# A change to a kernel

A Trainium2 kernel in raw Bass. Each change is traced through the code before it is run; then its result is given, and at the end why.

## The inputs

From the reference program:

~~~python
kernel_name = 'mk_perceiver_d1_seqx_r2_819b60'
~~~

The reference program's inputs, by name, type and shape:

~~~text
x: float32 [4, 128, 2048]
pos_BxS: int32 [4, 128]
ctx_1024: float32 [4, 2048, 512]
L0_xattn_attn_read_w: float32 [512, 3, 4]
L0_xattn_attn_read_g: float32 [1536]
L0_xattn_attn_read_b: float32 [1536]
L0_xattn_qkv_w: float32 [3, 512, 512]
L0_xattn_attn_wod_w: float32 [520, 512]
L0_xattn_attn_wab_w: float32 [112, 512]
L0_xattn_attn_wab_b: float32 [112]
L0_xattn_attn_du_w: float32 [512, 8]
L0_xattn_attn_du_b: float32 [512]
L0_xattn_mlp_read_w: float32 [512, 2, 4]
L0_xattn_mlp_read_g: float32 [1024]
L0_xattn_mlp_read_b: float32 [1024]
L0_xattn_mlp_wod_w: float32 [520, 2048]
L0_xattn_mlp_wab_w: float32 [112, 2048]
L0_xattn_mlp_wab_b: float32 [112]
L0_xattn_mlp_du_w: float32 [512, 8]
L0_xattn_mlp_du_b: float32 [512]
L0_attn_scales_q: float32 [16, 4096]
L0_attn_scales_k: float32 [16, 1024]
L0_attn_scales_v: float32 [16, 1024]
L0_attn_scales_o: float32 [32, 2048]
L0_attn_qw_q: int32 [2048, 4096]
L0_attn_qw_k: int32 [2048, 1024]
L0_attn_qw_v: int32 [2048, 1024]
L0_attn_qw_o: int32 [4096, 2048]
L0_ffn_base_w: float32 [2048, 2048]
L0_ffn_base_b: float32 [2048]
L0_ffn_A: float32 [64, 2048]
L0_ffn_B: float32 [16, 2048, 64]
L0_ffn_router_w: float32 [16, 2048]
~~~

## The kernel

This version passes the check below. Parts that the changes do not touch are left out, as marked.

~~~python
import numpy as np
import concourse.bass as bass
from concourse import mybir
from contextlib import ExitStack
F32 = mybir.dt.float32
F32R = mybir.dt.float32r
I32 = mybir.dt.int32
ALU = mybir.AluOpType
ACT = mybir.ActivationFunctionType
AXX = mybir.AxisListType.X
P = 128
B = 4
D = 2048
TOK = B * P
NT = 512
KD = D // P
# ... lines 17 to 22 left out
    def __init__(self, eng, sem, base=0):
        self.eng, self.sem, self.base, self.n = eng, sem, base, 0
# ... lines 25 to 29 left out
class Scope:
    def __init__(self, nc, ctx, prefix):
        self.nc, self.ctx, self.prefix, self.at, self.sems = nc, ctx, prefix, {}, []
        ctx.callback(self.end)
    def sb(self, name, shape, dt=F32):
        self.at[name] = -(-self.nc.sbuf_base // 32) * 32
        return self.ctx.enter_context(self.nc.sbuf_tensor(self.prefix + name, shape, dt))
    def over(self, host, row, name, shape, dt=F32):
        return self.nc.alloc_sbuf_tensor_at(self.prefix + name, shape, dt, offset=self.at[host] + row * 4 * NT)
    def banks(self):
        return [self.ctx.enter_context(self.nc.psum_tensor(f"{self.prefix}bank{i}", [P, NT], F32)) for i in range(8)]
    def sem(self, name):
        self.sems.append(self.nc.alloc_semaphore(name=self.prefix + name))
        return self.sems[-1]
# ... lines 44 to 53 left out
    def __init__(self, s, rows, ident):
        self.rows, self.ident = rows, ident
        self.XH = s.sb("XH", [P, KD, TOK], F32R)
        self.XL = s.sb("XL", [P, KD, TOK], F32R)
        self.turned = s.sem("x_turned")
        self.hi_done = s.sem("x_hi_done")
        self.lo_done = s.sem("x_lo_done")
# ... lines 61 to 85 left out
    def __init__(self, s, R, ident, rows):
        Turned.__init__(self, s, rows, ident)
        self.R = R
        self.stats = s.sb("ln_stats", [P, B, 4, 6])
        self.mv = s.sb("ln_mv", [P, B, 2])
        self.veps = s.sb("ln_veps", [P, B])
        self.rstd = s.sb("ln_rstd", [P, B])
        self.nhalf = s.sb("ln_nhalf", [P, 1])
        self.stats_done = s.sem("ln_stats_done")
        self.var_done = s.sem("ln_var_done")
        self.rstd_steps = s.sem("ln_rstd_steps")
        self.scaled = s.sem("ln_scaled")
# ... lines 98 to 135 left out
    def __init__(self, s, tiles, dram, scales=None):
        self.tiles, self.dram, self.scales = tiles, dram, scales
        self.raw = [s.sb(f"raw{n}", [P, GROUP, NT], I32 if scales is not None else F32) for n in range(RAW_SLOTS)]
        if scales is not None:
            self.scale = [s.sb(f"scale{n}", [P, GROUP * NT]) for n in range(SCALE_SLOTS)]
            self.scale_loaded = [s.sem(f"scale_loaded{n}") for n in range(SCALE_SLOTS)]
            self.scaled = s.sem("tile_scaled")
        self.WH = [s.sb(f"WH{n}", [P, NT], F32R) for n in range(PART_SLOTS)]
        self.WL = [s.sb(f"WL{n}", [P, NT], F32R) for n in range(PART_SLOTS)]
        self.raw_loaded = [s.sem(f"raw_loaded{n}") for n in range(RAW_SLOTS)]
        self.hi_done = s.sem("tile_hi_done")
        self.lo_done = s.sem("tile_lo_done")
        self.used = s.sem("tile_used")
# ... lines 149 to 176 left out
        eng.scalar_tensor_tensor(out=self.w(t), in0=self.raw[g][:, t % GROUP, :], scalar=-ZERO,
                                 in1=self.scale[g % SCALE_SLOTS][:, t % GROUP * NT:(t % GROUP + 1) * NT],
                                 op0=ALU.add, op1=ALU.mult).then_inc(self.scaled, 1)
# ... lines 180 to 197 left out
    def at_vector(self, eng, r, t):
        if not isinstance(r, int) or r * ROUND + t + LEAD + 1 < self.tiles:
            if self.scales is not None:
                self.dequantise(eng, r, t + LEAD + 1)
        if not isinstance(r, int) or r * ROUND + t + LEAD < self.tiles:
            self.low(eng, r, t + LEAD)
# ... lines 204 to 206 left out
    def at_scalar(self, eng, r, t):
        if not isinstance(r, int) or r * ROUND + t + LEAD < self.tiles:
            self.high(eng, r, t + LEAD)
    def product_features(self, eng, r, t, xh, xl, banks, first, last, free=None):
        eng.wait_ge(self.lo_done, r * ROUND + t + 1)
        wh, wl = self.WH[t % PART_SLOTS], self.WL[t % PART_SLOTS]
        for j, bank in enumerate(banks):
# ... lines 214 to 220 left out
    def product_tokens(self, eng, r, t, xh, xl, banks, first, last, free=None):
        eng.wait_ge(self.lo_done, r * ROUND + t + 1)
        wh, wl = self.WH[t % PART_SLOTS], self.WL[t % PART_SLOTS]
        for b, bank in enumerate(banks):
            if free:
                free(b)
            c = slice(b * P, (b + 1) * P)
            eng.matmul(bank[:, :], xh[:, c], wh[:, :], start=first, stop=False)
            eng.matmul(bank[:, :], xh[:, c], wl[:, :], start=False, stop=False)
            mm = eng.matmul(bank[:, :], xl[:, c], wh[:, :], start=False, stop=last)
        mm.then_inc(self.used, 1)
def grouped_query_attention(nc, R, ident, wstream, scales, rope, causal):
    NKV = 8
    REP = 4
    STEPS = NKV
    QT_TILES = KD
    O_TILES = REP * D // NT
    TILES = 4 * KD + STEPS * (QT_TILES + O_TILES)
# ... lines 239 to 241 left out
    with ExitStack() as ctx:
        s = Scope(nc, ctx, "g_")
        banks = s.banks()
        KT = s.sb("KT", [P, NKV, TOK])
        V = s.sb("V", [P, B, NKV * P])
        xn = [KT[:, 0:4, :].rearrange("p a n -> p (a n)"), KT[:, 4:8, :].rearrange("p a n -> p (a n)")]
        norm = Norm(s, R, ident, xn)
        st = Stream(s, TILES, wstream, scales)
        QT = s.sb("QT", [P, REP, TOK])
        turn = [s.sb(f"turn{n}", [P, TOK]) for n in range(2)]
        rt = s.sb("rope", [P, 2, P])
        mask = s.sb("mask", [P, P])
        Vcur = s.sb("Vcur", [P, B, P])
        S = s.sb("S", [P, B, P])
        E = s.sb("E", [P, B, P])
        PT = s.sb("PT", [P, TOK])
# ... lines 258 to 270 left out
        exp_done = s.sem("exp_done")
# ... lines 272 to 402 left out
            def copy_turned(i, j):
                h = (i - 1) * REP + j
                act.wait_ge(prob_turned, h + 1)
                if j:
                    act.wait_ge(pv_done, h)
                act.activation(PT[:, :], banks[5][:, :], ACT.Copy).then_inc(prob_copied, 1)
# ... lines 409 to 524 left out
XH_ = 512
C = 4
RH = 16
HS = XH_ // RH
AC = C - 1
PIECE = 4
# ... lines 531 to 533 left out
class Read:
    def __init__(self, s, st, outs, turned, Y, YH, YL, F, gamma, beta, ident):
        self.st, self.outs, self.XH, self.XL, self.Y = st, outs, turned.XH, turned.XL, Y
        self.YH, self.YL, self.F, self.gamma, self.beta, self.ident = YH, YL, F, gamma, beta, ident
# ... lines 538 to 548 left out
        self.turned = s.sem("y_turned")
# ... lines 550 to 553 left out
        st, tok = self.st, slice(b * P, (b + 1) * P)
# ... lines 555 to 599 left out
    def turn(self, eng, banks, n):
# ... lines 601 to 604 left out
        for b in range(B):
            mm = eng.transpose(banks[n % len(banks)][:, b * P:(b + 1) * P], self.Y[:, b, o, c * P:(c + 1) * P],
                               self.ident[:, :])
        mm.then_inc(self.turned, 1)
    def affine(self, eng, banks, n, first=1):
        eng.wait_ge(self.turned, max(n + 1, first))
        if n >= 2:
            eng.wait_ge(self.lo_done, n - 1)
        eng.activation(self.F[n % 2][:, :], banks[n % len(banks)][:, :], ACT.Identity, bias=self.beta[:, n:n + 1],
                       scale=self.gamma[:, n:n + 1]).then_inc(self.affine_done, 1)
        eng.wait_ge(self.affine_done, n + 1)
        eng.activation(self.YH[:, n, :], self.F[n % 2][:, :], ACT.Copy).then_inc(self.hi_done, 1)
    def low_part(self, eng, n):
        eng.wait_ge(self.hi_done, n + 1)
# ... lines 619 to 635 stand in the diff
        self.decay_log = s.sem("w_decay_log")
        self.delta_log = s.sem("w_delta_log")
        self.delta_done = s.sem("w_delta")
        self.coef_steps = s.sem("w_coef_steps")
        self.coef_done = s.sem("w_coef")
        self.arg_done = s.sem("w_arg")
        self.skip_done = s.sem("w_skip")
        self.a_done = s.sem("w_a")
# ... lines 644 to 678 stand in the diff
    def per_group(self, x):
        return x.unsqueeze(1).broadcast_to([P, HS, RH])
# ... lines 681 to 684 left out
    def pool(self, eng):
        for b in range(B):
            d = self.grouped(self.G[b][:, AC, :])
            eng.wait_ge(self.coef_done, b + 1)
            eng.wait_ge(self.delta_done, b + 1)
            for c in range(AC):
                last = eng.tensor_tensor(self.grouped(self.G[b][:, c, :]), d, self.of_channel(self.decay, b, c), ALU.mult)
            last.then_inc(self.arg_done, 1)
# ... lines 693 to 711 stand in the diff
        eng.wait_ge(self.coef_steps, 3 * b + 2)
        eng.reciprocal(self.cn[:, b, :], self.spl[:, b, :]).then_inc(self.coef_steps, 1)
        eng.wait_ge(self.coef_steps, 3 * b + 3)
        eng.scalar_tensor_tensor(out=self.cn[:, b, :], in0=self.cn[:, b, :], scalar=-1.0, in1=self.side[:, b, SIDE_B:P],
                                 op0=ALU.mult, op1=ALU.mult).then_inc(self.coef_done, 1)
    def channels(self, x, b):
        return x[:, b, :].rearrange("p (n c) -> p c n", c=C)
    def fold(self, eng, b):
        G = self.G[b]
        eng.wait_ge(self.a_done, b + 1)
        h = self.channels(self.H, b)[:, 0:AC, :]
        eng.tensor_tensor(h, h, G[:, 0:AC, :], ALU.mult).then_inc(self.folded, 1)
        eng.wait_ge(self.folded, b + 1)
        eng.wait_ge(self.coef_done, b + 1)
        for c in range(AC):
            last = eng.scalar_tensor_tensor(out=self.grouped(G[:, c, :]), in0=self.grouped(G[:, c, :]), scalar=-1.0,
                                            in1=self.of_channel(self.cn, b, c), op0=ALU.add, op1=ALU.mult)
# ... lines 729 to 759 stand in the diff
    HALF = HD // 2
    OUTS = 3
    TILES = KD // PIECE + OUTS * 4 + 4 + 1
    SCALE = 1.0 / float(np.sqrt(HD))
    QKV = KD // PIECE
    WOD = QKV + OUTS * 4
# ... lines 766 to 771 left out
    with ExitStack() as ctx:
        s = Scope(nc, ctx, "a_")
        banks = s.banks()
        norm = Norm(s, R, ident, [H[:, b, :] for b in range(B)])
        st = Stream(s, TILES, wstream)
        YH = norm.XH[:, 0:12, :]
        YL = norm.XL[:, 0:12, :]
        QT = s.over("XH", 12, "QT", [P, 4, TOK])
        KT = s.over("XL", 12, "KT", [P, 4, TOK])
        PT = s.over("XH", 0, "PT", [P, NH, P])
        OH = norm.XH[:, 4:8, :]
        OL = norm.XL[:, 4:8, :]
        Y = s.sb("Y", [P, B, OUTS, XH_])
        q_tok = Y[:, :, 0, :]
        k_tok = Y[:, :, 1, :]
        V = Y[:, :, 2, :]
        S = s.sb("S", [P, NH, P])
        F = [s.sb(f"F{n}", [P, TOK]) for n in range(2)]
# ... lines 790 to 798 left out
        mask = s.sb("mask", [P, P])
        nmax = s.sb("nmax", [P, NH])
# ... lines 801 to 812 stand in the diff
        sin_done = s.sem("sin_done")
# ... lines 814 to 822 left out
        exp_done = s.sem("exp_done")
# ... lines 824 to 827 left out
        o_done = s.sem("o_done")
        o_turned = s.sem("o_turned")
        o_high = s.sem("o_high")
        o_low = s.sem("o_low")
        block = ctx.enter_context(nc.Block())
        PROJ = QKV
        SIDE = WOD
        pieces4 = lambda ap: ap.rearrange("p (c t) -> p c t", c=4)
        @block.sync
        def _(sp):
# ... lines 838 to 844 stand in the diff
        @block.gpsimd
        def _(pool):
            norm.pool(pool)
            read.pool(pool)
            for n in range(2 * B):
                dst = (q_tok, k_tok)[n // B][:, n % B, :]
# ... lines 851 to 856 stand in the diff
                dve.wait_ge(x_loaded[b], 16)
# ... lines 858 to 874 left out
            link = Chain(dve, table_steps)
# ... lines 876 to 936 left out
            for b in range(B):
                dve.wait_ge(exp_done, 4 * (b + 1))
# ... lines 939 to 946 left out
                dve.tensor_tensor(O[:, :].rearrange("p (c r d) -> p c r d", c=4, r=4),
                                  banks[4][:, :].rearrange("p (c r d) -> p c r d", c=4, r=4),
                                  rinv[:, :].rearrange("p (r c) -> p c r", r=4).unsqueeze(3).broadcast_to([P, 4, 4, HD]),
                                  ALU.mult).then_inc(o_done, 1)
# ... lines 951 to 957 stand in the diff
            st.at_vector(dve, 0, SIDE + 2)
            write.fold(dve, B - 1)
            dve.wait_ge(st.used, TILES)
            write.update(dve, banks)
        @block.scalar
        def _(act):
            for b in range(2, B):
                act.dma_start(R[:, b, :], x[b, :, :]).then_inc(x_loaded[b], 16)
# ... lines 966 to 992 left out
            def exponents(b, r):
                n = 4 * b + r + 1
                act.wait_ge(max_done, n)
                if b and r == 0:
                    act.wait_ge(rinv_done, b)
                for h in range(4 * r, 4 * r + 4):
                    last = act.activation(S[:, h, :], S[:, h, :], ACT.Exp, bias=nmax[:, h:h + 1],
                                          accum_out=rsum[:, h:h + 1])
                last.then_inc(exp_done, 1)
            for r in range(4):
                exponents(0, r)
            for b in range(B):
                for r in range(4):
# ... lines 1006 to 1008 left out
                    act.activation(PT[:, 4 * r:4 * r + 4, :], banks[4 + r][:, :].rearrange("p (c q) -> p c q", c=4),
                                   ACT.Copy).then_inc(prob_copied, 1)
                if b + 1 < B:
                    exponents(b + 1, 0)
                    exponents(b + 1, 1)
                act.wait_ge(o_turned, b + 1)
# ... lines 1015 to 1024 stand in the diff
        def _(pe):
# ... lines 1026 to 1035 left out
            def project(o, use, free):
                for k in range(4):
                    pe.wait_ge(read.lo_done, 4 * o + k + 1)
                    st.product_tokens(pe, 0, PROJ + 4 * o + k, YH[:, 4 * o + k, :], YL[:, 4 * o + k, :], use, k == 0, k == 3,
                                      free if k == 0 else None)
# ... lines 1041 to 1047 left out
            for n in range(2 * B):
# ... lines 1049 to 1054 left out
                for c in range(4):
                    mm = pe.transpose(banks[4 + n % 4][:, c * P:(c + 1) * P], (q_tok, k_tok)[which][:, b, c * P:(c + 1) * P],
                                      ident[:, :])
                mm.then_inc(qk_turned, 1)
            def scores(b):
                pe.wait_ge(qk_copied, 2 * b + 2)
                t = slice(b * P, (b + 1) * P)
                for r in range(4):
# ... lines 1063 to 1065 left out
                    for c in range(4):
                        mm = pe.matmul(banks[r][:, c * P:(c + 1) * P], QT[f, c, t], KT[f, c, t], start=True, stop=True)
                    mm.then_inc(scores_done, 1)
            pe.wait_ge(v_read, B)
            scores(0)
            pe.wait_ge(qk_copied, 2 * B)
            for b in range(B):
# ... lines 1073 to 1079 stand in the diff
                if b + 1 < B:
                    scores(b + 1)
                pe.wait_ge(prob_copied, 4 * (b + 1))
                for c in range(4):
                    for r in range(4):
                        f = slice(HD * (4 * c + r), HD * (4 * c + r + 1))
                        mm = pe.matmul(banks[4][:, f], PT[:, 4 * r + c, :], V[:, b, f], start=True, stop=True)
                mm.then_inc(pv_done, 1)
                pe.wait_ge(o_done, b + 1)
                for c in range(4):
# ... lines 1090 to 1097 stand in the diff
def xattn_mlp(nc, R, H, ident, wstream, gamma_d, beta_d, side_bias_d, du_d):
    OUTS = 2
    M = 2048
    MB = M // NT
    GATE = KD // PIECE
    WOD = GATE + 8 * MB
    TILES = WOD + M // P + M // P // 4
    with ExitStack() as ctx:
        s = Scope(nc, ctx, "m_")
        banks = s.banks()
        turned = Turned(s, [H[:, b, :] for b in range(B)], ident)
        XH, XL = turned.XH, turned.XL
        gate = s.over("XH", 0, "gate", [P, M // P, TOK])
        st = Stream(s, TILES, wstream)
        YH = s.sb("YH", [P, 4 * OUTS, TOK], F32R)
        YL = s.sb("YL", [P, 4 * OUTS, TOK], F32R)
        Y = s.over("YH", 0, "Y", [P, B, OUTS, XH_])
        F = [s.sb(f"F{n}", [P, TOK]) for n in range(2)]
# ... lines 1116 to 1144 stand in the diff
        def _(dve):
            st.begin_vector(dve)
            turned.low_parts(dve, banks[0:4], 0)
# ... lines 1148 to 1166 left out
            def low_of_unit(m, c):
                dve.wait_ge(unit_high, 4 * m + c + 1)
                dve.tensor_tensor(piece(XL, m, c), F[c % 2][:, :], f32(piece(XH, m, c)), ALU.subtract).then_inc(unit_low, 1)
            def units_at(m, t):
# ... lines 1171 to 1174 left out
                if t == 4:
                    dve.wait_ge(unit_low, 4 * m + 4)
            for t in range(8):
                st.at_vector(dve, 0, GATE + t)
            with dve.Fori(1, MB) as m:
                for t in range(8):
                    st.at_vector(dve, m, GATE + t)
                    units_at(m - 1, t)
# ... lines 1183 to 1201 stand in the diff
            turned.high_parts(act, banks[0:4], 0)
            for t in range(2):
# ... lines 1204 to 1209 left out
            act.wait_ge(small_loaded, 64)
# ... lines 1211 to 1214 left out
            def silu(m, c):
                if c == 0:
                    act.wait_ge(st.used, m * ROUND + GATE + 4)
                act.activation(piece(gate, m, c), banks[c][:, :], ACT.Silu).then_inc(silu_done, 1)
            def high_of_unit(m, c):
                act.wait_ge(unit_done, 4 * m + c + 1)
                act.activation(piece(XH, m, c), F[c % 2][:, :], ACT.Copy).then_inc(unit_high, 1)
# ... lines 1222 to 1229 left out
            with act.Fori(1, MB) as m:
                block_of(m, False)
# ... lines 1232 to 1247 stand in the diff
            turned.turn(pe, banks[0:4], 1)
            for b in range(B):
                pe.wait_ge(turned.lo_done, 4 * (b + 1))
# ... lines 1251 to 1257 left out
            def block_of(m, first):
                for o in range(2):
# ... lines 1260 to 1264 left out
                    for k in range(4):
                        if first:
                            pe.wait_ge(read.lo_done, 4 * o + k + 1)
                        st.product_features(pe, m, GATE + 4 * o + k, YH[:, 4 * o + k, :], YL[:, 4 * o + k, :],
                                            banks[4 * o:4 * o + 4], k == 0, k == 3, free if k == 0 else None)
# ... lines 1270 to 1289 stand in the diff
    SCALING = 0.5
    AR = RANK + EXPERTS
    KE = EXPERTS * RANK // P
    NB = D // NT
    PER = KD + KE
    TILES = NB * PER
    BIG = 1024.0
    with ExitStack() as ctx:
        s = Scope(nc, ctx, "f_")
        banks = s.banks()
# ... lines 1300 to 1304 left out
        st = Stream(s, TILES, wstream)
        A = s.sb("A", [P, KD, AR])
        AH = s.sb("AH", [P, KD, AR], F32R)
# ... lines 1308 to 1313 stand in the diff
        key = s.sb("key", [P, B, EXPERTS])
        wt = s.sb("weights", [P, B, EXPERTS])
        small = s.sb("small", [P, 8, B])
        small_loaded = s.sem("small_loaded")
# ... lines 1318 to 1323 stand in the diff
        exp_done = s.sem("exp_done")
        rows_done = s.sem("rows_done")
        rows_turned = s.sem("rows_turned")
        rows_high = s.sem("rows_high")
        rows_low = s.sem("rows_low")
# ... lines 1329 to 1334 stand in the diff
        def _(sp):
            sp.dma_start(A[:, :, :], router).then_inc(small_loaded, 16)
            sp.dma_start(io[:, :], iota).then_inc(small_loaded, 16)
            sp.dma_start(bias_all[:, :], bias.broadcast_to([P, D])).then_inc(small_loaded, 16)
            st.loads(sp)
        @block.gpsimd
        def _(pool):
            norm.pool(pool)
            pool.wait_ge(small_loaded, 48)
            for b in range(B):
                pool.wait_ge(norm.scaled, b + 1)
                pool.tensor_tensor(R[:, b, :], R[:, b, :], bias_all[:, :], ALU.add).then_inc(bias_added, 1)
        @block.vector
        def _(dve):
            link = Chain(dve, steps)
            norm.vector(dve, banks)
# ... lines 1351 to 1360 stand in the diff
            dve.wait_ge(exp_done, 1)
            link(dve.tensor_reduce(small[:, 1, :], pr[:, :, :], AXX, ALU.add))
# ... lines 1363 to 1384 left out
            def rows(b):
                if b >= 2:
                    dve.wait_ge(rows_turned, 2 * (b - 1))
                dve.tensor_tensor(ET[b % 2].rearrange("p (e r) -> p e r", e=EXPERTS),
                                  wt[:, b, :].unsqueeze(2).broadcast_to([P, EXPERTS, RANK]),
                                  res[:, b, 0:RANK].unsqueeze(1).broadcast_to([P, EXPERTS, RANK]),
                                  ALU.mult).then_inc(rows_done, 1)
            def rows_low_parts(n):
                b, g = n // 2, n % 2
                dve.wait_ge(rows_high, n + 1)
                part = (slice(None), slice(4 * g, 4 * g + 4), slice(b * P, (b + 1) * P))
                dve.tensor_tensor(EL[part], banks[4 + n % 4][:, :].rearrange("p (c t) -> p c t", c=4), f32(EH[part]),
                                  ALU.subtract).then_inc(rows_low, 1)
            def add_output(r, t, n, b):
# ... lines 1399 to 1410 stand in the diff
            def block_of(n):
                for t in range(PER):
# ... lines 1413 to 1419 left out
        def _(act):
            norm.scalar(act, banks)
# ... lines 1422 to 1429 stand in the diff
                act.activation(EH[:, 4 * g:4 * g + 4, b * P:(b + 1) * P],
                               banks[4 + n % 4][:, :].rearrange("p (c t) -> p c t", c=4), ACT.Copy).then_inc(rows_high, 1)
            def store(n):
                act.wait_ge(out_added, (n + 1) * B)
                act.dma_start(out[:, :, bass.ds(n * NT, NT)].rearrange("b p d -> p b d"),
# ... lines 1435 to 1442 stand in the diff
                    if t == 4:
# ... lines 1444 to 1450 left out
        def _(pe):
            XH, XL = norm.XH, norm.XL
# ... lines 1453 to 1470 stand in the diff
                mm.then_inc(rows_turned, 1)
# ... lines 1472 to 1481 stand in the diff
            with pe.Fori(1, NB) as n:
                for t in range(PER):
                    products(n * ROUNDS, t, lambda b: pe.wait_ge(out_added, (n - 1) * B + b + 1))
def _tiles(w, k, n):
    t = w[k * P:(k + 1) * P, n * NT:(n + 1) * NT]
    return t if t.shape[1] == NT else np.pad(t, ((0, 0), (0, NT - t.shape[1])))
# ... lines 1488 to 1490 left out
def _read_tiles(w):
# ... lines 1492 to 1495 left out
    pieces = full.reshape(KD, P, P)
# ... lines 1497 to 1504 left out
def _side_tiles(wod, wab):
    w = _side(wod, wab)
    k = w.shape[0] // P
    return list(w.reshape(k // 4, 4, P, P).transpose(0, 2, 1, 3).reshape(k // 4, P, NT))
# ... lines 1509 to 1515 stand in the diff
    x = lambda name: np.asarray(i["L0_xattn_" + name])
    out = {"x": np.asarray(i["x"]), "pos": np.ascontiguousarray(np.asarray(i["pos_BxS"]).T)}
    wod = x("attn_wod_w")
    out["a_stream"] = _stream(_read_tiles(x("attn_read_w")) + [_tiles(x("qkv_w")[o].T, k, 0) for o in range(3) for k in range(4)]
                              + _side_tiles(wod, x("attn_wab_w")) + [_tiles(wod[:XH_].T, k, 0) for k in range(4)])
# ... lines 1521 to 1528 stand in the diff
        out[p + "_side_bias"] = _side_bias(x(q + "_wab_b"))
        out[p + "_du"] = np.concatenate([x(q + "_du_w").T, x(q + "_du_b")[None]], 0)
# ... lines 1531 to 1554 left out
def perceiver_layer(nc, t, out):
    with ExitStack() as ctx:
        R = ctx.enter_context(nc.sbuf_tensor("residual", [P, B, D], F32))
        ident = ctx.enter_context(nc.sbuf_tensor("identity", [P, P], F32))
# ... lines 1559 to 1564 left out
        with nc.sbuf_tensor("hidden", [P, B, D], F32) as H:
# ... lines 1566 to 1580 left out
~~~

## The check

Each version is built for the chip and then run in the instruction-level simulator with its race detector on. The run must end, and the outputs must be finite and agree with the reference within bounds. A version can fail by a data race, a semaphore race, a deadlock, NaN or inf, wrong values, a read of memory that it has not written, or a refusal by the build. The simulator fills memory that was never written with NaN and refuses most reads of bytes that still belong to an earlier tile.

## Change 1, to the kernel above

~~~diff
--- before.py
+++ after.py
@@ -619,17 +619,17 @@
         eng.tensor_tensor(self.YL[:, n, :], self.F[n % 2][:, :], f32(self.YH[:, n, :]), ALU.subtract)\
            .then_inc(self.lo_done, 1)
 class Write:
-    def __init__(self, s, st, side_end, H, R, G, log, side, DLT, ident, side_bias, DU):
-        self.st, self.side_end = st, side_end
-        self.H, self.R, self.G, self.log, self.side, self.DLT = H, R, G, log, side, DLT
+    def __init__(self, s, H, R, G, side, sideT, ident, side_bias, DU):
+        self.H, self.R, self.G = H, R, G
+        self.log = [g[:, 0, :] for g in G]
+        self.side, self.sideT = side, sideT
         self.ident, self.side_bias, self.DU = ident, side_bias, DU
         self.decay = s.sb("decay", [P, B, RH * AC])
         self.spl = s.sb("decay_log", [P, B, RH * AC])
         self.cn = s.sb("coef", [P, B, RH * AC])
-        self.side_product_done = s.sem("w_side_product")
+        self.biased = s.sem("w_side_biased")
+        self.side_turned = s.sem("w_side_turned")
         self.side_done = s.sem("w_side")
-        self.side_turned = s.sem("w_side_turned")
-        self.dlt_done = s.sem("w_dlt")
         self.pre_done = s.sem("w_pre")
         self.abs_done = s.sem("w_abs")
         self.exp_done = s.sem("w_exp")
@@ -644,35 +644,30 @@
         self.folded = s.sem("w_folded")
         self.factors_done = s.sem("w_factors")
         self.multiplied = s.sem("w_multiplied")
-        self.updated = s.sem("w_updated")
-    def turn_side(self, eng, src, b):
-        eng.wait_ge(self.side_done, b + 1)
-        eng.transpose(src[:, P:2 * P], self.side[:, b, :], self.ident[:, :]).then_inc(self.side_turned, 1)
+    def turn_side(self, eng, dst, b):
+        eng.wait_ge(self.biased, b + 1)
+        eng.transpose(dst, self.sideT[:, b * P:(b + 1) * P], self.ident[:, :]).then_inc(self.side_turned, 1)
     def expand_delta(self, eng, dst, b):
-        eng.wait_ge(self.dlt_done, b + 1)
-        eng.matmul(dst[:, :], self.DLT[0:9, b * P:(b + 1) * P], self.DU[0:9, :], start=True, stop=True)\
+        eng.wait_ge(self.biased, b + 1)
+        eng.matmul(dst[:, :], self.sideT[0:9, b * P:(b + 1) * P], self.DU[0:9, :], start=True, stop=True)\
            .then_inc(self.pre_done, 1)
-    def copy_turned(self, eng, src, b):
-        eng.wait_ge(self.side_turned, b + 1)
-        eng.activation(self.DLT[0:9, b * P:(b + 1) * P], src[0:9, P:2 * P], ACT.Copy).then_inc(self.dlt_done, 1)
-    def logs(self, eng, pre, b):
-        log = self.log[b % 2]
+    def add_bias(self, eng, src, b):
+        eng.activation(self.sideT[:, b * P:(b + 1) * P], src, ACT.Identity, bias=self.side_bias[:, 0:1])\
+           .then_inc(self.biased, 1)
+    def exponents(self, eng, pre, b):
         eng.wait_ge(self.side_done, b + 1)
         eng.activation(self.spl[:, b, :], self.side[:, b, SIDE_A:SIDE_B], ACT.Abs).then_inc(self.abs_done, 1)
         eng.wait_ge(self.pre_done, b + 1)
-        if b >= 2:
-            eng.wait_ge(self.delta_done, b - 1)
-        eng.activation(log, pre[:, :], ACT.Abs).then_inc(self.abs_done, 1)
+        eng.activation(self.log[b], pre[:, :], ACT.Abs).then_inc(self.abs_done, 1)
         eng.wait_ge(self.abs_done, 2 * b + 1)
         eng.activation(self.spl[:, b, :], self.spl[:, b, :], ACT.Exp, scale=-1.0).then_inc(self.exp_done, 1)
         eng.wait_ge(self.abs_done, 2 * b + 2)
-        eng.activation(log, log, ACT.Exp, scale=-1.0).then_inc(self.exp_done, 1)
-        if b:
-            self.decays(eng, b - 1)
+        eng.activation(self.log[b], self.log[b], ACT.Exp, scale=-1.0).then_inc(self.exp_done, 1)
+    def logs(self, eng, b):
         eng.wait_ge(self.exp_done, 2 * b + 1)
         eng.activation(self.spl[:, b, :], self.spl[:, b, :], ACT.Ln, bias=1.0).then_inc(self.decay_log, 1)
         eng.wait_ge(self.exp_done, 2 * b + 2)
-        eng.activation(log, log, ACT.Ln, bias=1.0).then_inc(self.delta_log, 1)
+        eng.activation(self.log[b], self.log[b], ACT.Ln, bias=1.0).then_inc(self.delta_log, 1)
     def decays(self, eng, b):
         eng.wait_ge(self.arg_done, b + 1)
         eng.activation(self.G[b][:, 0:AC, :], self.G[b][:, 0:AC, :], ACT.Exp, scale=-1.0).then_inc(self.a_done, 1)
@@ -693,19 +688,16 @@
             eng.wait_ge(self.arg_done, b + 1)
             eng.tensor_tensor(d, d, self.per_group(self.side[:, b, SIDE_SKIP:SIDE_SKIP + RH]), ALU.mult)\
                .then_inc(self.skip_done, 1)
-    def add_bias(self, eng, src, b):
-        if b < B - 1:
-            eng.wait_ge(self.side_product_done, b + 1)
-        else:
-            eng.wait_ge(self.st.used, self.side_end)
-        eng.tensor_tensor(self.side[:, b, :], src[:, 0:P], self.side_bias[:, :], ALU.add).then_inc(self.side_done, 1)
+    def copy_turned(self, eng, src, b):
+        eng.wait_ge(self.side_turned, b + 1)
+        eng.tensor_copy(self.side[:, b, :], src).then_inc(self.side_done, 1)
     def softplus(self, eng, pre, b):
         eng.wait_ge(self.side_done, b + 1)
         eng.wait_ge(self.decay_log, b + 1)
         eng.scalar_tensor_tensor(out=self.decay[:, b, :], in0=self.side[:, b, SIDE_A:SIDE_B], scalar=0.0,
                                  in1=self.spl[:, b, :], op0=ALU.max, op1=ALU.add).then_inc(self.coef_steps, 1)
         eng.wait_ge(self.delta_log, b + 1)
-        eng.scalar_tensor_tensor(out=self.G[b][:, AC, :], in0=pre[:, :], scalar=0.0, in1=self.log[b % 2],
+        eng.scalar_tensor_tensor(out=self.G[b][:, AC, :], in0=pre[:, :], scalar=0.0, in1=self.log[b],
                                  op0=ALU.max, op1=ALU.add).then_inc(self.delta_done, 1)
         eng.wait_ge(self.coef_steps, 3 * b + 1)
         eng.tensor_scalar(self.spl[:, b, :], self.decay[:, b, :], SSM_EPS, None, ALU.add).then_inc(self.coef_steps, 1)
@@ -729,31 +721,37 @@
         if self.R is not None:
             last = eng.tensor_tensor(self.R[:, b, :], self.R[:, b, :], self.H[:, b, :], ALU.add)
         last.then_inc(self.factors_done, 1)
+    POOL_ADDS = 1
     def update(self, eng, banks):
+        target = self.H if self.R is None else self.R
         for b in range(B):
             G = self.G[b]
             eng.wait_ge(self.skip_done, b + 1)
             eng.wait_ge(self.factors_done, b + 1)
             eng.tensor_tensor(G[:, :, :], G[:, :, :], banks[b][:, :].unsqueeze(1).broadcast_to([P, C, XH_]), ALU.mult)\
                .then_inc(self.multiplied, 1)
+            if b >= self.POOL_ADDS:
+                x = self.channels(target, b)
+                eng.wait_ge(self.multiplied, b + 1)
+                eng.tensor_tensor(x, x, G[:, :, :], ALU.add)
+    def pool_update(self, eng):
+        target = self.H if self.R is None else self.R
+        for b in range(self.POOL_ADDS):
+            x = self.channels(target, b)
             eng.wait_ge(self.multiplied, b + 1)
-            x = self.channels(self.H if self.R is None else self.R, b)
-            eng.tensor_tensor(x, x, G[:, :, :], ALU.add).then_inc(self.updated, 1)
-def side_products(pe, st, t0, pieces, xh, xl, banks, batches, done):
+            eng.tensor_tensor(x, x, self.G[b][:, :, :], ALU.add)
+def side_products(pe, st, t0, pieces, xh, xl, dst, tok, last, done=None, ready=None):
     for t in range(pieces // 4):
         pe.wait_ge(st.lo_done, t0 + t + 1)
+        if ready:
+            ready(t)
         wh, wl = st.WH[(t0 + t) % PART_SLOTS], st.WL[(t0 + t) % PART_SLOTS]
         for j in range(4):
             k, w = 4 * t + j, slice(j * P, (j + 1) * P)
-            for b, bank in zip(batches, banks):
-                tok, out = slice(b * P, (b + 1) * P), bank[:, 0:P]
-                pe.matmul(out, xh[:, k, tok], wh[:, w], start=k == 0, stop=False)
-                pe.matmul(out, xh[:, k, tok], wl[:, w], start=False, stop=False)
-                mm = pe.matmul(out, xl[:, k, tok], wh[:, w], start=False, stop=k == pieces - 1)
-                if k == pieces - 1 and b < B - 1:
-                    mm.then_inc(done, 1)
-        if batches[-1] == B - 1:
-            mm.then_inc(st.used, 1)
+            pe.matmul(dst, wh[:, w], xh[:, k, tok], start=k == 0, stop=False)
+            pe.matmul(dst, wh[:, w], xl[:, k, tok], start=False, stop=False)
+            mm = pe.matmul(dst, wl[:, w], xh[:, k, tok], start=False, stop=k == pieces - 1)
+        mm.then_inc(st.used if last else done, 1)
 def xattn_attention(nc, R, H, ident, x, wstream, gamma_d, beta_d, pos_d, inv_d, causal, side_bias_d, du_d):
     NH = 16
     HD = XH_ // NH
@@ -801,12 +799,12 @@
         rsum = s.sb("rsum", [P, NH])
         rinv = s.sb("rinv", [P, NH])
         O = F[0]
-        side_bias = s.sb("side_bias", [P, P])
+        side_bias = s.sb("side_bias", [P, 1])
         DU = s.sb("DU", [9, XH_])
-        write = Write(s, st, WOD + 1, H, None,
-                      [s.over(x, row, f"G{n}", [P, C, XH_]) for n, (x, row) in enumerate((("XH", 8), ("XL", 0), ("XL", 8), ("XH", 0)))],
-                      [q_tok[:, 0, :], k_tok[:, 0, :]], q_tok[:, 1, :].rearrange("p (b n) -> p b n", b=B), k_tok[:, 1, :],
-                      ident, side_bias, DU)
+        side_product_done = s.sem("side_product_done")
+        write = Write(s, H, None, [s.over(x, row, f"G{n}", [P, C, XH_]) for n, (x, row) in
+                                   enumerate((("XH", 8), ("XL", 0), ("XL", 8), ("XH", 0)))],
+                      q_tok[:, 1, :].rearrange("p (b n) -> p b n", b=B), k_tok[:, 1, :], ident, side_bias, DU)
         x_loaded = [s.sem(f"x_loaded{b}") for b in range(B)]
         small_loaded = s.sem("small_loaded")
         table_steps = s.sem("table_steps")
@@ -838,7 +836,7 @@
             for b in range(2):
                 sp.dma_start(R[:, b, :], x[b, :, :]).then_inc(x_loaded[b], 16)
             for dst, src in ((gamma[:, :], gamma_d), (beta[:, :], beta_d), (posi[:, :], pos_d), (inv[:, :], inv_d),
-                             (mask[:, :], causal), (side_bias[:, :], side_bias_d.broadcast_to([P, P])), (DU[:, :], du_d)):
+                             (mask[:, :], causal), (side_bias[:, :], side_bias_d), (DU[:, :], du_d)):
                 sp.dma_start(dst, src).then_inc(small_loaded, 16)
             st.loads(sp)
         SMALL = 7 * 16
@@ -851,6 +849,7 @@
                 pool.wait_ge(rope_mult, n + 1)
                 pool.tensor_tensor(dst, dst, F[n % 2][:, :], ALU.add).then_inc(rope_done, 1)
             write.pool(pool)
+            write.pool_update(pool)
         @block.vector
         def _(dve):
             def moments(b):
@@ -951,7 +950,7 @@
                 dve.wait_ge(o_high, b + 1)
                 tok = slice(b * P, (b + 1) * P)
                 dve.tensor_tensor(OL[:, :, tok], pieces4(banks[5][:, :]), f32(OH[:, :, tok]), ALU.subtract).then_inc(o_low, 1)
-                write.add_bias(dve, banks[6], b)
+                write.copy_turned(dve, banks[6][:, P:2 * P], b)
                 write.softplus(dve, banks[7], b)
                 if b:
                     write.fold(dve, b - 1)
@@ -1015,10 +1014,14 @@
                 act.activation(OH[:, :, b * P:(b + 1) * P], pieces4(banks[5][:, :]), ACT.Copy).then_inc(o_high, 1)
                 if b + 1 < B:
                     exponents(b + 1, 2)
-                write.copy_turned(act, banks[6], b)
+                act.wait_ge(*((side_product_done, b + 1) if b + 1 < B else (st.used, SIDE + 1)))
+                write.add_bias(act, banks[6][:, 0:P], b)
                 if b + 1 < B:
                     exponents(b + 1, 3)
-                write.logs(act, banks[7], b)
+                write.exponents(act, banks[7], b)
+                if b:
+                    write.decays(act, b - 1)
+                write.logs(act, b)
             st.at_scalar(act, 0, SIDE + 2)
             write.decays(act, B - 1)
         @block.tensor
@@ -1073,7 +1076,7 @@
                 for r in range(4):
                     pe.wait_ge(exp_done, 4 * b + r + 1)
                     if b:
-                        pe.wait_ge((o_done, o_low, write.dlt_done, write.delta_done)[r], b)
+                        pe.wait_ge((o_done, o_low, write.side_done, write.delta_done)[r], b)
                     for c in range(4):
                         mm = pe.transpose(banks[4 + r][:, c * P:(c + 1) * P], S[:, 4 * r + c, :], ident[:, :])
                     mm.then_inc(prob_turned, 1)
@@ -1090,8 +1093,9 @@
                     mm = pe.transpose(banks[5][:, c * P:(c + 1) * P], O[:, c * P:(c + 1) * P], ident[:, :])
                 mm.then_inc(o_turned, 1)
                 pe.wait_ge(o_low, b + 1)
-                side_products(pe, st, SIDE, 4, OH, OL, banks[6:7], [b], write.side_product_done)
-                write.turn_side(pe, banks[6], b)
+                side_products(pe, st, SIDE, 4, OH, OL, banks[6][:, 0:P], slice(b * P, (b + 1) * P), b == B - 1,
+                              side_product_done)
+                write.turn_side(pe, banks[6][:, P:2 * P], b)
                 write.expand_delta(pe, banks[7], b)
             for k in range(4):
                 st.product_tokens(pe, 0, SIDE + 1 + k, OH[:, k, :], OL[:, k, :], banks[0:4], k == 0, k == 3)
@@ -1116,29 +1120,30 @@
         gamma = s.sb("gamma", [P, 4 * OUTS])
         beta = s.sb("beta", [P, 4 * OUTS])
         read = Read(s, st, OUTS, turned, Y, YH, YL, F, gamma, beta, ident)
-        side_bias = s.sb("side_bias", [P, P])
+        side_bias = s.sb("side_bias", [P, 1])
         DU = s.sb("DU", [9, XH_])
-        log = [s.sb(f"log{n}", [P, XH_]) for n in range(2)]
-        write = Write(s, st, WOD + 4 + M // P // 4, H, R,
-                      [s.over(x, row, f"G{n}", [P, C, XH_]) for n, (x, row) in enumerate((("YH", 0), ("YH", 4), ("YL", 0), ("YL", 4)))],
-                      [x[:, :] for x in log], F[1][:, :].rearrange("p (b n) -> p b n", b=B), F[0], ident, side_bias, DU)
+        write = Write(s, H, R, [s.over(x, row, f"G{n}", [P, C, XH_]) for n, (x, row) in
+                                enumerate((("YH", 0), ("YH", 4), ("YL", 0), ("YL", 4)))],
+                      F[1][:, :].rearrange("p (b n) -> p b n", b=B), F[0], ident, side_bias, DU)
         small_loaded = s.sem("small_loaded")
         silu_done = s.sem("silu_done")
         unit_done = s.sem("unit_done")
         unit_high = s.sem("unit_high")
         unit_low = s.sem("unit_low")
         block = ctx.enter_context(nc.Block())
-        SIDE = WOD + 4
+        OUT = WOD + M // P // 4
+        PRE = (banks[2], banks[3], banks[0], banks[1])
         @block.sync
         def _(sp):
             for dst, src in ((gamma[:, :], gamma_d), (beta[:, :], beta_d),
-                             (side_bias[:, :], side_bias_d.broadcast_to([P, P])), (DU[:, :], du_d)):
+                             (side_bias[:, :], side_bias_d), (DU[:, :], du_d)):
                 sp.dma_start(dst, src).then_inc(small_loaded, 16)
             st.loads(sp)
         @block.gpsimd
         def _(pool):
             read.pool(pool)
             write.pool(pool)
+            write.pool_update(pool)
         def piece(x, m, c):
             return x[:, bass.ds(4 * m + c, 1), :].rearrange("p a n -> p (a n)")
         @block.vector
@@ -1183,19 +1188,18 @@
             for t in range(5):
                 st.at_vector(dve, 0, WOD + t)
                 units_at(MB - 1, t)
-            dve.wait_ge(small_loaded, 64)
-            for t in range(WOD + 5, SIDE + 4):
+            for n, t in enumerate(range(OUT + 1, TILES)):
                 st.at_vector(dve, 0, t)
-            for b in range(B):
-                write.add_bias(dve, banks[4 + b], b)
-            for n, t in enumerate(range(SIDE + 4, TILES)):
-                st.at_vector(dve, 0, t)
-                if 3 <= n < 3 + B:
-                    write.softplus(dve, banks[4 + n - 3], n - 3)
-                if 5 <= n < 5 + B:
-                    write.fold(dve, n - 5)
+                if n == 0:
+                    for b in range(B):
+                        write.copy_turned(dve, banks[1][:, b * P:(b + 1) * P], b)
+                if n in (4, 5):
+                    for b in (2 * n - 8, 2 * n - 7):
+                        write.softplus(dve, PRE[b], b)
+                if n in (7, 9, 11, 13):
+                    write.fold(dve, (n - 7) // 2)
             dve.wait_ge(st.used, TILES)
-            write.update(dve, banks)
+            write.update(dve, banks[4:8])
         @block.scalar
         def _(act):
             st.begin_scalar(act)
@@ -1232,16 +1236,19 @@
             for t in range(4):
                 st.at_scalar(act, 0, WOD + t)
                 high_of_unit(MB - 1, t)
-            for t in range(WOD + 4, SIDE + 4):
+            act.wait_ge(st.used, OUT)
+            for b in range(B):
+                write.add_bias(act, banks[0][:, b * P:(b + 1) * P], b)
+            for n, t in enumerate(range(OUT, TILES)):
                 st.at_scalar(act, 0, t)
-            for n, t in enumerate(range(SIDE + 4, TILES)):
-                st.at_scalar(act, 0, t)
-                if n == 0:
+                if n in (2, 3):
+                    for b in (2 * n - 4, 2 * n - 3):
+                        write.exponents(act, PRE[b], b)
+                if n == 4:
                     for b in range(B):
-                        write.copy_turned(act, banks[4 + b], b)
-                if 2 <= n < 2 + B:
-                    write.logs(act, banks[4 + n - 2], n - 2)
-            write.decays(act, B - 1)
+                        write.logs(act, b)
+                if 8 <= n < 8 + B:
+                    write.decays(act, n - 8)
         @block.tensor
         def _(pe):
             turned.turn(pe, banks[0:4], 0)
@@ -1270,20 +1277,20 @@
             block_of(0, True)
             with pe.Fori(1, MB) as m:
                 block_of(m, False)
-            def project(t, k):
-                st.product_tokens(pe, 0, t, XH[:, k, :], XL[:, k, :], banks[0:4], k == 0, k == M // P - 1)
             pe.wait_ge(silu_done, 4 * MB)
-            for k in range(4):
-                project(WOD + k, k)
-            pe.wait_ge(unit_low, 4 * MB)
-            side_products(pe, st, SIDE, M // P, XH, XL, banks[4:8], range(B), write.side_product_done)
-            for k in range(4, M // P):
-                project(WOD + M // P // 4 + k, k)
-                for b in range(B):
-                    if k == 4:
-                        write.turn_side(pe, banks[4 + b], b)
-                    if k == 5:
-                        write.expand_delta(pe, banks[4 + b], b)
+            side_products(pe, st, WOD, M // P, XH, XL, banks[0][:, :], slice(0, TOK), True,
+                          ready=lambda t: pe.wait_ge(unit_low, 4 * t + 4))
+            for k in range(M // P):
+                st.product_tokens(pe, 0, OUT + k, XH[:, k, :], XL[:, k, :], banks[4:8], k == 0, k == M // P - 1)
+                if k == 0:
+                    for b in range(B):
+                        write.turn_side(pe, banks[1][:, b * P:(b + 1) * P], b)
+                        if b < 2:
+                            write.expand_delta(pe, PRE[b], b)
+                if k == 1:
+                    pe.wait_ge(write.side_done, B)
+                    for b in (2, 3):
+                        write.expand_delta(pe, PRE[b], b)
 def routed_ffn(nc, R, ident, wstream, router, iota, bias, out):
     EXPERTS = 16
     RANK = 64
@@ -1308,6 +1315,7 @@
         AL = s.sb("AL", [P, KD, AR], F32R)
         bias_all = s.sb("bias", [P, D])
         io = s.sb("iota", [P, EXPERTS])
+        sideT = s.sb("sideT", [AR, TOK])
         res = s.sb("res", [P, B, AR])
         pr = s.sb("probs", [P, B, EXPERTS])
         one = [s.sb(f"one{n}", [P, B, EXPERTS]) for n in range(2)]
@@ -1318,6 +1326,8 @@
         a_high = s.sem("a_high")
         a_low = s.sem("a_low")
         bias_added = s.sem("bias_added")
+        side_done = s.sem("side_done")
+        side_copied = s.sem("side_copied")
         res_done = s.sem("res_done")
         steps = s.sem("routing_steps")
         shifted = s.sem("logits_shifted")
@@ -1329,6 +1339,7 @@
         out_added = s.sem("out_added")
         out_stored = s.sem("out_stored")
         block = ctx.enter_context(nc.Block())
+        ROWS_AT = 4
         ROUNDS = PER // ROUND
         bce = lambda ap: ap.unsqueeze(2).broadcast_to([P, B, EXPERTS])
         @block.sync
@@ -1351,10 +1362,10 @@
             dve.wait_ge(a_high, 1)
             dve.tensor_tensor(AL[:, :, :], A[:, :, :], f32(AH[:, :, :]), ALU.subtract).then_inc(a_low, 1)
             st.begin_vector(dve)
+            for t in range(2):
+                st.at_vector(dve, 0, t)
             dve.wait_ge(res_done, 1)
-            for b in range(B):
-                last = dve.tensor_copy(res[:, b, :], banks[b][:, 0:AR])
-            link(last)
+            link(dve.tensor_copy(res[:, :, :], banks[5][:, 0:B * AR].rearrange("p (b n) -> p b n", b=B)))
             logits = res[:, :, RANK:AR]
             link(dve.tensor_reduce(small[:, 0, :], logits, AXX, ALU.max))
             dve.tensor_tensor(pr[:, :, :], logits, bce(small[:, 0, :]), ALU.subtract).then_inc(shifted, 1)
@@ -1399,12 +1410,12 @@
                 dve.wait_ge(st.used, r * ROUND + t + 1)
                 o = R[:, b, bass.ds(n * NT, NT)]
                 dve.tensor_tensor(o, banks[b][:, :], o, ALU.add).then_inc(out_added, 1)
-            for t in range(PER):
+            for t in range(2, PER):
                 st.at_vector(dve, 0, t)
-                if t < B:
-                    rows(t)
-                if 2 <= t < 2 + 2 * B:
-                    rows_low_parts(t - 2)
+                if ROWS_AT - 2 <= t < ROWS_AT - 2 + B:
+                    rows(t - ROWS_AT + 2)
+                if ROWS_AT <= t < ROWS_AT + 2 * B:
+                    rows_low_parts(t - ROWS_AT)
             dve.wait_ge(bias_added, B)
             for b in range(B):
                 add_output(0, PER - 1, 0, b)
@@ -1422,8 +1433,6 @@
             act.wait_ge(small_loaded, 48)
             act.activation(AH[:, :, :], A[:, :, :], ACT.Copy).then_inc(a_high, 1)
             st.begin_scalar(act)
-            act.wait_ge(shifted, 1)
-            act.activation(pr[:, :, :], pr[:, :, :], ACT.Exp).then_inc(exp_done, 1)
             def rows_high_parts(n):
                 b, g = n // 2, n % 2
                 act.wait_ge(rows_turned, n + 1)
@@ -1435,8 +1444,14 @@
                               R[:, :, bass.ds(n * NT, NT)]).then_inc(out_stored, 16)
             for t in range(PER):
                 st.at_scalar(act, 0, t)
-                if 2 <= t < 2 + 2 * B:
-                    rows_high_parts(t - 2)
+                if t == 0:
+                    act.wait_ge(side_done, 1)
+                    act.activation(sideT[:, :], banks[4][0:AR, :], ACT.Copy).then_inc(side_copied, 1)
+                if t == 2:
+                    act.wait_ge(shifted, 1)
+                    act.activation(pr[:, :, :], pr[:, :, :], ACT.Exp).then_inc(exp_done, 1)
+                if ROWS_AT <= t < ROWS_AT + 2 * B:
+                    rows_high_parts(t - ROWS_AT)
             def block_of(n):
                 for t in range(PER):
                     st.at_scalar(act, n * ROUNDS, t)
@@ -1453,18 +1468,23 @@
             norm.tensor(pe, banks)
             pe.wait_ge(norm.lo_done, 4 * B)
             pe.wait_ge(a_low, 1)
-            for b in range(B):
-                c = slice(b * P, (b + 1) * P)
-                for k in range(KD):
-                    pe.matmul(banks[b][:, 0:AR], XH[:, k, c], AH[:, k, :], start=k == 0, stop=False)
-                    pe.matmul(banks[b][:, 0:AR], XH[:, k, c], AL[:, k, :], start=False, stop=False)
-                    mm = pe.matmul(banks[b][:, 0:AR], XL[:, k, c], AH[:, k, :], start=False, stop=k == KD - 1)
-            mm.then_inc(res_done, 1)
+            for k in range(KD):
+                pe.matmul(banks[4][0:AR, :], AH[:, k, :], XH[:, k, :], start=k == 0, stop=False)
+                pe.matmul(banks[4][0:AR, :], AL[:, k, :], XH[:, k, :], start=False, stop=False)
+                mm = pe.matmul(banks[4][0:AR, :], AH[:, k, :], XL[:, k, :], start=False, stop=k == KD - 1)
+            mm.then_inc(side_done, 1)
+            def turn_side():
+                pe.wait_ge(side_copied, 1)
+                for b in range(B):
+                    mm = pe.transpose(banks[5][:, b * AR:(b + 1) * AR], sideT[:, b * P:(b + 1) * P], ident[0:AR, 0:AR])
+                mm.then_inc(res_done, 1)
             def turn_rows(n):
                 b, g = n // 2, n % 2
                 pe.wait_ge(rows_done, b + 1)
                 if n >= 4:
                     pe.wait_ge(rows_low, n - 3)
+                elif n == 0:
+                    pe.wait_ge(steps, 1)
                 for c in range(4):
                     mm = pe.transpose(banks[4 + n % 4][:, c * P:(c + 1) * P], ET[b % 2][:, (4 * g + c) * P:(4 * g + c + 1) * P],
                                       ident[:, :])
@@ -1472,10 +1492,11 @@
             def products(r, t, free):
                 xh, xl = (XH[:, t, :], XL[:, t, :]) if t < KD else (EH[:, t - KD, :], EL[:, t - KD, :])
                 st.product_tokens(pe, r, t, xh, xl, banks[0:4], t == 0, t == PER - 1, free if t == 0 else None)
-            pe.wait_ge(steps, 1)
             for t in range(PER):
-                if 2 <= t < 2 + 2 * B:
-                    turn_rows(t - 2)
+                if t == 1:
+                    turn_side()
+                if ROWS_AT <= t < ROWS_AT + 2 * B:
+                    turn_rows(t - ROWS_AT)
                 if t == KD:
                     pe.wait_ge(rows_low, 2 * B)
                 products(0, t, None)
@@ -1509,7 +1530,7 @@
 def _side_bias(b):
     one = np.zeros(RH, b.dtype)
     one[8] = 1.0
-    return np.concatenate([one, b[2 * RH * AC:], b[:2 * RH * AC]]).reshape(1, P)
+    return np.concatenate([one, b[2 * RH * AC:], b[:2 * RH * AC]]).reshape(P, 1)
 def _columns(g):
     return np.ascontiguousarray(g.reshape(-1, P).T)
 def _layouts(i):
@@ -1521,8 +1542,7 @@
     ctx = np.asarray(i["ctx_1024"])
     wod = x("mlp_wod_w")
     out["m_stream"] = _stream(_read_tiles(x("mlp_read_w")) + [_tiles(ctx[o].T, k, n) for n in range(4) for o in range(2) for k in range(4)]
-                              + [_tiles(wod[:XH_].T, k, 0) for k in range(4)] + _side_tiles(wod, x("mlp_wab_w"))
-                              + [_tiles(wod[:XH_].T, k, 0) for k in range(4, 16)])
+                              + _side_tiles(wod, x("mlp_wab_w")) + [_tiles(wod[:XH_].T, k, 0) for k in range(16)])
     for p, q in (("a", "attn"), ("m", "mlp")):
         out[p + "_gamma"] = _columns(x(q + "_read_g"))
         out[p + "_beta"] = _columns(x(q + "_read_b"))
~~~

### Trace

1. Hunks in order.
- `Write.__init__`: `log[b]` becomes `G[b][:, 0, :]`; `DLT` becomes `sideT`; semaphores `w_side_biased` and `w_side_turned` serve, while `w_side_product`, `w_dlt` and `w_updated` go.
- `turn_side`, `expand_delta`, `add_bias`, `exponents`, `logs`, `copy_turned`: bias moves to ScalarE on the feature-major product, and VectorE copies the transposed side out.
- `update`/`pool_update`: batch 0's last add moves to GpSimd.
- `side_products`: weights become stationary, features land on partitions, and an optional `ready(t)` is added.
- Attention: bank 6 halves, `side_bias` as [P, 1], a new `side_product_done`.
- MLP: side tiles at `WOD..WOD+3`, output tiles from `OUT = WOD + 4` into banks 4–7, side product in bank 0, transposes in bank 1, `PRE` = banks 2, 3, 0, 1.
- FFN: side product in bank 4, `sideT`, transposes in bank 5, routing moved later, its rows turned from tile `ROWS_AT = 4`.
- Layouts: `_side_bias` is (P, 1); `m_stream` is reordered.

2. `log` over `G` in attention. G3 is XH rows 0–3, the bytes of `PT`. Does ScalarE overwrite `PT` while TensorE still reads it? `exponents(…, 3)` follows `act.wait_ge(o_turned, b + 1)`; that transpose follows `o_done`, which follows `pv_done`. The PV matmuls are finished. G0, G1 and G2 lie on YH/YL rows whose projections ended before `pe.wait_ge(v_read, B)`. GpSimd overwrites `G[b][:, 0, :]` only after `delta_done`, which is VectorE's read of `log[b]`. Sound.

3. `sideT` in attention is `k_tok[:, 1, :]`, now written on all 128 partitions. Its last transposes precede `pe.wait_ge(qk_copied, 2 * B)`, which precedes any `o_turned`. Orders hold.

4. Attention bank 6. ScalarE reads columns 0:P before incrementing `biased`; TensorE writes P:2P after waiting for it; VectorE reads after `side_turned`; the next write is batch b+1's r = 2 transpose, behind `write.side_done >= b`. There is one owner at a time. Bank 7 is held to `delta_done` in the same manner.

5. Attention deadlock for b = 0. ScalarE: `exponents(1, 2)`, wait `side_product_done >= 1`, bias, `exponents(1, 3)`, then `side_done >= 1` from VectorE. VectorE's copy needs only TensorE's transpose, which needs `biased`. `softplus` needs `logs(0)`, which needs nothing later from VectorE. For b = 3 the wait is `st.used >= SIDE + 1`, raised by `last`. This closes. Some VectorE lines there are left out.

6. `pool_update`: batch 0 waits `multiplied >= 1`, and VectorE's multiply sits behind `factors_done >= 1`, so the H/R bytes are settled. Operands are all SBUF, legal for GpSimd.

7. Side bias: the `[P, 1]` bias is read by ScalarE, which has `act.wait_ge(small_loaded, 64)` in the MLP; the removed VectorE wait guarded a read that moved. `DU` is read by TensorE behind `biased`, so it is covered transitively. The attention ScalarE wait is in left-out lines.

8. MLP indices. `TILES = WOD + 20`, `OUT = WOD + 4`. The stream gives 4 side tiles then 16 output tiles, which matches. `ready(t)` waits for `unit_low` 4, 8, 12, 16; pieces 4t..4t+3 are unit block m = t. Data are right.

9. MLP progress around `WOD + 3`. ScalarE, in order:
`for t in range(4): st.at_scalar(act, 0, WOD + t); high_of_unit(MB - 1, t)`, then `act.wait_ge(st.used, OUT)`, the four biases, and only then `st.at_scalar(act, 0, OUT)`, which makes `high(OUT + LEAD)`.
VectorE: `for t in range(5): st.at_vector(dve, 0, WOD + t); units_at(MB - 1, t)`. At t = 4 `at_vector(WOD + 4)` calls `low(OUT + LEAD)`. The low part subtracts the high part of that tile, so it must wait for ScalarE's `high(OUT + LEAD)`.
Question: is anything behind that VectorE wait needed before ScalarE may pass `st.used >= OUT`?

10. `st.used >= OUT` needs side tile WOD+3 done, and that tile waits `unit_low >= 16` through `ready(3)`. The 16th increment is `low_of_unit(3, 3)` on VectorE. Whether it runs in `units_at(3, 3)` or `units_at(3, 4)` is in four left-out lines (1171 to 1174). What is printed: the loop goes to t = 4; the wait `unit_low >= 4 * m + 4` sits at t == 4; `F[c % 2]` has two buffers; and `low_of_unit` needs `unit_high`, which ScalarE makes after `unit_done`. That shape is a low part one step behind its unit, with the last at t = 4.
On that reading: VectorE at t = 4 waits for `high(OUT + LEAD)`; ScalarE waits for `used >= OUT`; TensorE waits for `unit_low >= 16`; VectorE would give it only after its first wait. The cycle is closed on every schedule. Before the change tiles WOD..WOD+3 were `project(WOD + k, k)`, which needed only earlier units, and ScalarE had no explicit `used` wait there.

11. MLP bank 1. After tile OUT, TensorE runs `turn_side` for b = 0..3 into `banks[1][:, b * P:(b + 1) * P]`, each raising `side_turned`. VectorE's `copy_turned` for b = 0 waits only `side_turned >= 1` and reads bank 1 while the transpose of b = 1 may write it, as `biased >= 2` is ScalarE's affair. The Trainium skill's PSUM page says a TensorE write and a VectorE read in one bank and quadrant collide even at disjoint columns. Does `at_vector(OUT + 1)` order them? Through slot reuse it could wait on `used`: with PART_SLOTS = LEAD that would be `used >= OUT + 2`, after the transposes; with one slot more, only `used >= OUT + 1`, before them. The constants are left out. With PART_SLOTS = LEAD, though, `at_scalar(WOD + 3)` would itself need `used >= WOD + 4` before `high_of_unit(3, 3)`, again a cycle. With LEAD + 1 slots the conflict stands open.

12. `PRE[2]`, `PRE[3]` reuse banks 0 and 1 behind `side_done >= 4`, after all biases and copies. F[0] and F[1] are free once `used >= OUT`. Banks 4–7 are free after `unit_low >= 16`.

13. FFN: the output is `banks[4][0:80, :]`, the transposes take 320 columns of bank 5, and `ident[0:AR, 0:AR]` is 80 by 80. `turn_side` at t = 1 needs ScalarE's copy at t = 0; `pr` Exp at t = 2 needs `shifted`, which VectorE reaches after tiles 0 and 1. `turn_rows(0)` waits `steps >= 1`, the copy out of bank 5. No cycle.

14. Weighing: attention and the FFN hold. In the MLP the cycle VectorE → ScalarE → TensorE → VectorE at tile OUT comes before the bank 1 transposes and, given the likely place of `low_of_unit(3, 3)`, is certain. If that part runs earlier, the bank 1 conflict is next. The forecast is a hang.

Verdict before the run: it deadlocks (chance of passing: 12 in 100).

### Result

The version deadlocked.

~~~text
DeadlockException: Deadlock detected!
simulate(): machine quiescent with 46 timeline(s) still parked — deadlock:
  core 0 I-2218: parked on SemWait { wait: SyncWait { sync_type: semaphore, id: 131, ant_name: Some("m_w_coef"), wait_mode: sem_ge_imm, wait_value: Some(1), wait_reg: None }, receive_overhead_ns: 8 }
  core 0 I-2500: parked on SemWait { wait: SyncWait { sync_type: semaphore, id: 108, ant_name: Some("m_tile_hi_done"), wait_mode: sem_ge_imm, wait_value: Some(43), wait_reg: None }, receive_overhead_ns: 7 }
  core 0 I-2945: parked on SemWait { wait: SyncWait { sync_type: semaphore, id: 110, ant_name: Some("m_tile_used"), wait_mode: sem_ge_imm, wait_value: Some(40), wait_reg: None }, receive_overhead_ns: 8 }
  core 0 I-3696: parked on SemWait { wait: SyncWait { sync_type: semaphore, id: 142, ant_name: Some("m_unit_low"), wait_mode: sem_ge_imm, wait_value: Some(16), wait_reg: None }, receive_overhead_ns: 29 }
[cut]
~~~

## Trying a fix

Steps 9 and 10 found it: VectorE parks on `m_tile_hi_done` 43, ScalarE on `m_tile_used` 40, TensorE on `m_unit_low` 16. The repair issues the last unit's low part before tile `OUT`'s wait and, for step 11's bank 1 overlap, the next fault, awaits all four transposes.

~~~diff
--- before.py
+++ after.py
@@ -1186,10 +1186,13 @@
                     st.at_vector(dve, m, GATE + t)
                     units_at(m - 1, t)
-            for t in range(5):
+            for t in range(4):
                 st.at_vector(dve, 0, WOD + t)
                 units_at(MB - 1, t)
+            units_at(MB - 1, 4)
+            st.at_vector(dve, 0, OUT)
             for n, t in enumerate(range(OUT + 1, TILES)):
                 st.at_vector(dve, 0, t)
                 if n == 0:
+                    dve.wait_ge(write.side_turned, B)
                     for b in range(B):
                         write.copy_turned(dve, banks[1][:, b * P:(b + 1) * P], b)
~~~

ScalarE issues `high_of_unit(3, 3)` before its wait for `used`, so `units_at(MB - 1, 4)` can finish, raise `unit_low` to 16 and release tile 39; ScalarE then makes the high part that `at_vector(OUT)` awaits. The wait for four `side_turned` needs only biases already issued, so it adds no cycle. The remaining risk is a later MLP or FFN race that the hang hid; both orders looked closed on the printed lines, so a pass is likely. Chance of passing: 82 in 100.

The patched version passed the check.

The run confirms that the reordered lines clear the hang; it also bears out step 10's reading of `units_at`, whose body is left out. The wait for four transposes was never tested alone, so its need is not proven by a run. It is not only biases that it needs: TensorE's transposes also follow tile `OUT`'s product. The patch cures the fault, giving up the overlap of copies with later transposes; the patched version was not run on a chip.

## Why change 1 failed

The code decides the rule: an in-order engine must not stop on a count whose last increment depends on work queued behind that stop. Before the change tiles `WOD` to `WOD + 3` needed nothing of the last unit, and ScalarE had no explicit wait for `used` before tile `WOD + 4`, so VectorE's low part got its high part and the last unit followed. The slot wait of the high part is in left-out lines: with three slots, tile 42 would itself ask for `used` ≥ 40, so the explicit wait may not be the only one that closes the cycle. The semaphore waits themselves form the cycle, so a chip would hang too (not run).

The trace in hindsight. The trace's forecast of a hang was right; steps 9 and 10 decided it. Step 4 writes one bound a count too low: in the code batch b + 1's r = 2 transpose waits for `write.side_done` ≥ b + 1, so its conclusion holds. Step 10 placed `low_of_unit(3, 3)` at t = 4 by inference from left-out lines, and the parked waits bear it out.

Step 11's bank 1 conflict was not reached by the failing run. The patched version lacks it: VectorE waits for `side_turned` ≥ B before the first copy.

Step 11's slot doubt partly closes. VectorE's stop, with LEAD likely 2, means tile 41's high part was made before tile 39 was used. Two slots would not allow that. With three or more, slot reuse for tile 43 asks at most for `used` ≥ `OUT + 1`, which comes before the transposes and does not order them.

To carry over. When a product moves ahead of other work, or an engine gains a wait, follow each stop back through the other engines to the increments that end it, and check that none of them depends on work that the stopped engine still has queued behind that stop, such as a prefetched part.
